# Vision mixer: convolution, pointwise gating, layer norm, bidirectional selective scan

A Trainium2 kernel in raw Bass, and a series of changes to it. Each change is traced through the code, then its result is given.

The kernel runs a convolution, a pointwise stage, a layer norm, a bidirectional selective scan and an output stage, each with its own SBUF and PSUM buffers. In `convolution`, SP loads two `xraw` buffers in turn, while the other engines build Toeplitz weights and evacuate PSUM. In `scan`, each pass runs over 24 units, and small side tasks (`conv`, `prep`, `norm`, `gate`, `slice_out`) are placed at fixed unit numbers beside the scan. These tasks share one PSUM tensor, `prep_ps`, of [128, 512] fp32, which is one bank: PE writes it, and ACT or DVE reads it before the next PE write. Every engine has its own instruction stream, so semaphores such as `prep_done`, `prep_out`, `gated`, `z_out` and `centred` carry all the order between them.

## The inputs

The reference program's inputs, by name, type and shape:

~~~text
x: float32 [8, 96, 64, 64]
L0_conv_plk_filter: float32 [96, 1, 17, 17]
L0_conv_bn1_gamma: float32 [96]
L0_conv_bn1_beta: float32 [96]
L0_conv_bn1_mean: float32 [96]
L0_conv_bn1_var: float32 [96]
L0_conv_pw_weight: float32 [96, 96]
L0_conv_bn2_gamma: float32 [96]
L0_conv_bn2_beta: float32 [96]
L0_conv_bn2_mean: float32 [96]
L0_conv_bn2_var: float32 [96]
L0_conv_se_w1: float32 [32, 96]
L0_conv_se_b1: float32 [32]
L0_conv_se_w2: float32 [96, 32]
L0_conv_se_b2: float32 [96]
L0_conv_gamma: float32 [1]
L1_conv_ln_g: float32 [96]
L1_conv_ln_b: float32 [96]
L1_conv_W_in: float32 [96, 384]
L1_conv_conv_w: float32 [192, 4]
L1_conv_conv_b: float32 [192]
L1_conv_W_xproj: float32 [192, 38]
L1_conv_W_dt: float32 [6, 192]
L1_conv_b_dt: float32 [192]
L1_conv_A_log: float32 [192, 16]
L1_conv_D: float32 [192]
L1_conv_W_out: float32 [192, 96]
~~~

## The kernel

This version passes the check below. Parts that the changes do not touch are left out, as marked.

~~~python
from contextlib import ExitStack
from functools import partial
import concourse.bass as bass
from concourse import mybir
F32 = mybir.dt.float32
BF16 = mybir.dt.bfloat16
ALU = mybir.AluOpType
ACT = mybir.ActivationFunctionType
AX_X = mybir.AxisListType.X
P = 128
B, C, H, W = 8, 96, 64, 64
L = H * W
BN_EPS = 1e-5
LN_EPS = 1e-5
K = 17
PAD = K // 2
XH = W // 2
SHIFTS = PAD + 1
CB = 4
BATCHES = C // CB
FCOLS = SHIFTS * 2
FROWS = 2 * K
CY, CX = 16, 4
ROWS = CY + 2 * PAD
CELLS = 2 * PAD // CX + 1
CELL = CELLS * CX
NCY = H // CY
NEAR = CELLS // 2
XC = W // CX
XP = XC + 2 * NEAR
YG = 4
NYG = CY // YG
DI = 192
HALF = DI // 2
DS = 16
DR = 6
DCONV = 4
T = 1024
SL = 512
NS = L // SL
CHUNKS = L // T
HALO = DCONV - 1
XN = T + 2 * HALO
GC = P // DS
UNITS = DI // GC
HU = UNITS // 2
QN = 32 // GC
ITERS = B * CHUNKS
EXP_LN = 6
LEAD = 8
POOL_UNITS = (2, 6, 10, 14, 18, 22)
def upper(ap):
    return ap.bitcast(BF16)[:, 1::2]
def upper3(ap):
    return ap.bitcast(BF16)[:, :, 1::2]
def wait(eng, sem, count, when=True):
    if when is True or not isinstance(when, (bool, int)) or when:
        eng.wait_ge(sem, count)
# ... lines 59 to 90 left out
def load_exp_ln(nc):
    nc.scalar.add_instruction(mybir.InstLoadActFuncSet(name=nc.get_next_instruction_name(), act_func_set_id=EXP_LN, ins=[], outs=[]))
def convolution(nc, d, hs):
    with ExitStack() as ctx:
        def sb(name, shape, dt=F32):
            return ctx.enter_context(nc.sbuf_tensor(name, shape, dt))
        def sem(name):
            return ctx.enter_context(nc.semaphore(name))
# ... lines 99 to 114 left out
        pw = [ctx.enter_context(nc.psum_tensor(f"pw{i}", [P, SL], F32)) for i in range(2)]
        pc = [ctx.enter_context(nc.psum_tensor(f"pc{i}", [P, SL], F32)) for i in range(CB)]
# ... lines 117 to 125 left out
        inside_set = sem("inside_set")
        raw_zero = sem("raw_zero")
        pads_zero = sem("pads_zero")
        x_ready = sem("x_ready")
        w_ready = sem("w_ready")
        w_evac = [sem(f"w_evac{i}") for i in range(2)]
        conv_done = [sem(f"conv_done{i}") for i in range(2)]
        h_evac = [sem(f"h_evac{i}") for i in range(CB)]
        NCONST = 3 + 3 + 4
        X_DMAS = 2 + 2 * 3
        with nc.Block() as block:
            @block.sync
            def _(sp):
                for i in range(3):
                    sp.dma_start(filt[i * FROWS:(i + 1) * FROWS, :], d["filter_cols"]).then_inc(const_in, 16)
                sp.dma_start(band_f[:, :], d["band"]).then_inc(const_in, 16)
                sp.dma_start(masks[:, :], d["split_masks"]).then_inc(const_in, 16)
                for i, name in enumerate(("gamma", "beta", "mean", "var")):
                    sp.dma_start(bnp[:, i, :], d["bn1_" + name].partition_broadcast(P)).then_inc(const_in, 16)
                rows = d["x_cols"].rearrange("(a y) c b x -> a y (c b x)", a=2)
                def load(buf, at):
                    cols = bass.ds(at, CB * B * XH)
                    def put(p, q, a, lo, n):
                        sp.dma_start(xraw[buf][p:p + n, q, :], rows[a, lo:lo + n, cols]).then_inc(x_in[buf], 16)
                    put(PAD, 0, 0, 0, ROWS)
                    put(ROWS + PAD, 0, 1, 0, 2 * PAD)
                    put(ROWS + 3 * PAD, 0, 1, 2 * PAD, PAD)
                    for q in range(1, NCY - 1):
                        lo = q * CY - PAD
                        sp.dma_start(xraw[buf][:, q, :], rows[:, lo:lo + ROWS, cols]).then_inc(x_in[buf], 16)
                    put(0, NCY - 1, 0, H - ROWS + PAD, 2 * PAD)
                    put(2 * PAD, NCY - 1, 0, H - PAD, PAD)
                    put(ROWS - PAD, NCY - 1, 1, H - ROWS, ROWS)
                sp.wait_ge(raw_zero, 1)
                for i in range(2):
                    load(i, i * CB * B * XH)
                with sp.Fori(0, BATCHES // 2) as i:
                    for par in range(2):
                        ch = (2 * i + par + 2) % BATCHES * CB
                        sp.wait_ge(x_ready, 2 * i + par + 1)
                        load(par, ch * (B * XH))
                for i in range(2):
                    sp.wait_ge(x_in[i], 16 * X_DMAS * (BATCHES // 2 + 1))
            @block.gpsimd
            def _(pool):
                for i in range(2):
                    nc.gpsimd.memset(xraw[i][:, 0, :], 0.0)
                    last = nc.gpsimd.memset(xraw[i][:, NCY - 1, :], 0.0)
                last.then_inc(raw_zero, 1)
                for i in range(2):
                    nc.gpsimd.memset(xpad[i][:, :, :, :, 0:NEAR], 0.0)
                    last = nc.gpsimd.memset(xpad[i][:, :, :, :, NEAR + XC:XP], 0.0)
                last.then_inc(pads_zero, 1)
                pool.wait_ge(wide_ready, 5)
                def take(s, buf):
                    nc.gpsimd.tensor_copy(part[buf][:, :, :], upper3(wide[:, :, bass.ds(s * (CB * CELL), CB * CELL)])).then_inc(part_ready, 1)
                take(0, 0)
                take(1, 1)
                with pool.Fori(0, BATCHES // 2) as i:
                    for par in range(2):
                        pool.wait_ge(w_ready, NYG * (2 * i + par + 1))
                        take(2 * i + par + 2, par)
            @block.scalar
            def _(act):
                act.wait_ge(const_in, 16 * (NCONST - 1))
                act.wait_ge(eps_set, 1)
                nc.scalar.activation(bnt[:, 0, :], bnp[:, 3, :], ACT.Sqrt, bias=eps[:, 0:1]).then_inc(bn_sqrt, 1)
                def evacuate_weights(s, buf, yg, batches_before):
                    bank = yg % 2
                    if batches_before is not None:
                        act.wait_ge(conv_done[buf], CB * batches_before)
                    act.wait_ge(w_ready, NYG * s + yg + 1)
                    src = pw[bank][:, 0:YG * CB * CELL].rearrange("p (y n o) -> p y n o", y=YG, o=CX)
                    to = toep[buf][:, :, yg * YG * CX:(yg + 1) * YG * CX].rearrange("p n (y o) -> p y n o", o=CX)
                    nc.scalar.copy(to, src).then_inc(w_evac[bank], 1)
                for yg in range(NYG):
                    evacuate_weights(0, 0, yg, None)
# ... lines 203 to 210 left out
            def _(dve):
# ... lines 212 to 216 left out
                for k in range(4):
                    nc.vector.memset(inside[ROWS * k:ROWS * k + PAD, 0:1], 0.0).then_inc(inside_set, 1)
                    nc.vector.memset(inside[ROWS * k:ROWS * (k + 1) - PAD, 1:2], 1.0).then_inc(inside_set, 1)
                dve.wait_ge(const_in, 16 * (NCONST - 1))
                f = filt[:, :]
# ... lines 222 to 233 left out
                for h in range(2):
                    to = wide[:, h, 0:C * CELL].rearrange("p (c s x o) -> p x c s o", c=C, x=2, o=2)
                    for xh in range(2):
                        cells = [s for s in range(CELLS) if 0 <= 2 * s + h - xh < SHIFTS]
                        k0 = 2 * cells[0] + h - xh
                        k1 = 2 * cells[-1] + h - xh
                        nc.vector.tensor_copy(to[:, xh, :, cells[0]:cells[-1] + 1, :], by_shift[:, :, k0:k1 + 1:2, :]).then_inc(wide_ready, 1)
                dve.wait_ge(bn_dve, 1)
                nc.vector.tensor_tensor(scale[:, 1, :], bnt[:, 1, :], bnp[:, 0, :], ALU.mult).then_inc(bn_dve, 1)
# ... lines 243 to 305 left out
def tap_rows():
    pieces = []
    for tap in range(DCONV):
        lo = 0
        while lo < C:
            j, at = divmod(tap * C + lo, P)
            hi = min(C, lo + P - at)
            pieces.append((tap, lo, hi, j, at))
            lo = hi
    return pieces
def channel_rows():
    return [(0, 0, 0, 0, HALF), (0, HALF, 1, 0, P - HALF), (1, 0, 1, P - HALF, HALF), (1, 64, 1, P - HALF, HALF)]
# ... lines 318 to 351 left out
def pointwise(nc, d, hs, gate, w):
    with ExitStack() as ctx:
        def sb(name, shape, dt=F32):
            return ctx.enter_context(nc.sbuf_tensor(name, shape, dt))
        def sem(name):
            return ctx.enter_context(nc.semaphore(name))
        HID = 32
        GROUPS = B * XH // 4
        GPB = GROUPS // B
# ... lines 361 to 380 left out
        pt = [ctx.enter_context(nc.psum_tensor(f"pt{i}", [P, SL], F32)) for i in range(2)]
        pp = [ctx.enter_context(nc.psum_tensor(f"pp{i}", [P, SL], F32)) for i in range(2)]
        ps = [ctx.enter_context(nc.psum_tensor(f"ps{i}", [P, SL], F32)) for i in range(2)]
# ... lines 384 to 402 left out
            def _(sp):
                for dst, src in loads:
                    sp.dma_start(dst, src).then_inc(p_in, 16)
                for b in range(B):
                    sp.wait_ge(gelu_done, GPB * (b + 1))
                    sp.dma_start(d["act_scr"][b], act_out[b % 2][:, :, :].rearrange("c y x -> c (y x)")).then_inc(g_out[b % 2], 16)
                for i in range(2):
                    sp.wait_ge(g_out[i], 16 * (B // 2))
            @block.gpsimd
            def _(pool):
                for dst, src in mixer.loads:
                    pool.dma_start(dst, src).then_inc(w_loaded, 16)
# ... lines 415 to 507 left out
def normalise(nc, d, gate, w):
    RING = 8
    NX = 4
    with ExitStack() as ctx:
        def sb(name, shape, dt=F32):
            return ctx.enter_context(nc.sbuf_tensor(name, shape, dt))
        def sem(name):
            return ctx.enter_context(nc.semaphore(name))
# ... lines 516 to 528 left out
        px = [ctx.enter_context(nc.psum_tensor(f"px{i}", [P, SL], F32)) for i in range(NX)]
        pv = [ctx.enter_context(nc.psum_tensor(f"pv{i}", [P, SL], F32)) for i in range(NX)]
# ... lines 531 to 547 left out
            def _(sp):
                sp.dma_start(averager[:, :], d["averager"]).then_inc(ln_const, 16)
                sp.dma_start(one[:, :], d["ident"][0:C, 0:C]).then_inc(ln_const, 16)
                sp.dma_start(lng[:, 0:1], d["ln_g"].unsqueeze(1)).then_inc(ln_const, 16)
                sp.dma_start(lng[:, 1:2], d["ln_b"].unsqueeze(1)).then_inc(ln_const, 16)
                def load(b, s):
                    r = s % RING
                    after(sp, added, NS * b + s - RING + 1)
                    sp.dma_start(h_in[:, r, :], d["act_scr"][b, :, s * SL:(s + 1) * SL]).then_inc(loaded[r], 16)
                    sp.dma_start(x_in[:, r, :], d["x_tok"][b, :, s * SL:(s + 1) * SL]).then_inc(loaded[r], 16)
                over_first(sp, (0, load))
                sp.wait_ge(ln_set, 1)
                sp.dma_start(xn[:, :, 0:HALO].rearrange("b c t -> c b t"), zero[:, :, :]).then_inc(halo, 16)
                sp.dma_start(xn[:, :, HALO + L:].rearrange("b c t -> c b t"), zero[:, :, :]).then_inc(halo, 16)
                sp.wait_ge(halo, 32)
                for r in range(RING):
                    sp.wait_ge(stored[r], 16 * (NS // RING))
# ... lines 565 to 589 left out
            def _(pe):
                pe.wait_ge(centrer_made, 1)
                def centre(b, s):
                    pe.wait_ge(added, NS * b + s + 1)
                    after(pe, scaled, NS * b + s - NX + 1)
                    nc.tensor.matmul(px[s % NX][0:C, :], centrer[:, :], x1[:, s % RING, :], start=True, stop=True).then_inc(centred, 1)
                def variance(b, s):
                    pe.wait_ge(squared, NS * b + s + 1)
                    after(pe, ln_ready, NS * b + s - NX + 1)
                    nc.tensor.matmul(pv[s % NX][0:C, :], averager[:, :], sq[:, s % RING, :], start=True, stop=True).then_inc(var_ready, 1)
                over_first(pe, (3, centre), (1, variance))
            @block.scalar
            def _(act):
                act.wait_ge(ln_set, 1)
                def square(b, s):
                    act.wait_ge(centred, NS * b + s + 1)
                    after(act, var_ready, NS * b + s - RING + 1)
                    nc.scalar.activation(sq[:, s % RING, :], px[s % NX][0:C, :], ACT.Square).then_inc(squared, 1)
                def invert(b, s):
                    r = s % RING
                    act.wait_ge(var_ready, NS * b + s + 1)
                    after(act, rs_ready, NS * b + s - RING + 1)
                    nc.scalar.activation(ln[:, r, :], pv[s % NX][0:C, :], ACT.Ln, bias=eps[:, 0:1]).then_inc(ln_ready, 1)
                    after(act, scaled, NS * b + s - RING + 1)
                    act.wait_ge(ln_ready, NS * b + s + 1)
                    nc.scalar.activation(rs[:, r, :], ln[:, r, :], ACT.Exp, scale=-0.5).then_inc(rs_ready, 1)
                def store(b, s):
                    act.wait_ge(affine, NS * b + s + 1)
                    act.dma_start(xn[b, :, HALO + s * SL:HALO + (s + 1) * SL], xo[:, s % RING, :]).then_inc(stored[s % RING], 16)
                over_first(act, (4, square), (2, invert), (0, store))
def scan(nc, d, w, gate_all):
    with ExitStack() as ctx:
        def sb(name, shape, dt=F32):
            return ctx.enter_context(nc.sbuf_tensor(name, shape, dt))
        def sem(name):
            return ctx.enter_context(nc.semaphore(name))
        def pair(name, make=None):
            return [(make or sem)(f"{name}{i}") for i in range(2)]
        DRIVE_LAG, SCAN_LAG, C_LAG = 1, 2, 3
        BY_POOL = POOL_UNITS
        POOL_QUADS = tuple(sorted({n % 8 // 2 for n in BY_POOL}))
        POOL_LEAD = 2
        NDA, NSLOT, NHR, NHC = 4, 3, 4, 6
        NBLK = SL // P
# ... lines 634 to 666 left out
        u_ps = [ctx.enter_context(nc.psum_tensor(f"u_ps{i}", [P, 2 * SL], F32)) for i in range(NSLOT)]
        y_ps = ctx.enter_context(nc.psum_tensor("y_ps", [P, SL], F32))
        prep_ps = ctx.enter_context(nc.psum_tensor("prep_ps", [P, SL], F32))
# ... lines 670 to 715 left out
        norm_stored = sem("norm_stored_first")
        CARRY_AT = 10
        SKIP_AT = 3
        NPREP = 10
        PART = (slice(0, SL), slice(SL, T), slice(T, T + SL))
        HALVES = (slice(0, T), slice(T, T + SL))
        SILU_AT = 0
        LOW_AT = 1
        DT_AT = (3, 4, 5)
        CONV_AT = ((13, 14, 14), (15, 16, 16), (17, 18, 18))
        SUM_AT = (7, 8, 9)
        U_AT = (10, 12)
        BSPLIT_AT = 5
        XN_AT = 0
        FIRST_LOAD_AT = 13
        BC_AT, B_RAW_AT, B_SPLIT_STORE_AT, STACK_AT = 4, 5, 7, 8
        B_AT = (11, 13)
        C_AT = (14, 16, 18, 20)
        DT_STORE_AT = (10, 12)
        U_STORE_AT = (12, 14)
        TAP_ROWS = tap_rows()
        NG = UNITS // 8
        SLICE_AT, Z_AT = 15, (21, 22)
        SUM_Y_AT, PROJECT_AT, RES_AT, OUT_STORE_AT = (0, 10), 11, 12, 13
        NORM_IN_AT, NORM_GATE_AT, CENTRE_AT, TOKENS_AT, SQUARE_AT, SCALE_AT = 5, 10, 12, 13, 14, 15
        TURN_AT, NORM_OUT_AT, NORM_STORE_AT = 20, 21, 22
        NORM_PASSES = 2 * (ITERS - CHUNKS)
        CHANNELS = (slice(0, SL), slice(SL, SL + SL // 2))
        SLICE_DMAS = 7
        Y_STORE_AT = tuple(8 * (g + 1) + 1 if g < NG - 1 else UNITS for g in range(NG))
        NPD = len(BY_POOL)
        NDD = UNITS - NPD
        def by_dve(n):
            return sum(1 for m in range(n) if m not in BY_POOL)
        def by_pool(n):
# ... lines 751 to 770 left out
        OUT_LAG = 2 * CHUNKS
        def slice_of(it):
            return it // CHUNKS - 1, (it + 1) % CHUNKS * T
        def norm_slice(it, dr):
            return it // CHUNKS + 1, it * 3 % CHUNKS * T + dr * SL
        def run(eng, *tasks):
            def ahead(kind, pn):
                for m in range(UNITS):
# ... lines 779 to 819 left out
        with nc.Block() as block:
            @block.sync
            def _(sp):
# ... lines 823 to 954 left out
                def slice_out(m, k, it, dr, norming):
                    if m == OUT_STORE_AT:
                        image, at = slice_of(it)
                        made, = ready(k + 1)
                        sp.wait_ge(res_ready, made)
                        sp.dma_start(d["out"][image, :, bass.ds(at + dr * SL, SL)], res[:, :]).then_inc(out_stored, 16)
# ... lines 961 to 974 left out
                LAST = 2 * ITERS
# ... lines 976 to 978 left out
                sp.wait_ge(slice_in, 16 * SLICE_DMAS * (LAST - OUT_LAG + 1))
                sp.wait_ge(out_stored, 16 * (LAST - OUT_LAG))
                sp.wait_ge(xn_in, 96 * (LAST + 2))
                sp.wait_ge(b_raw_in, 16 * (LAST + 1))
# ... lines 983 to 996 left out
            def _(pe):
                def front(u, n, it, dr):
                    if (was := earlier(DRIVE_LAG, u, n, it, dr)) is None:
                        return
# ... lines 1001 to 1007 left out
                    for i in range(2):
                        sl = slice(i * SL, (i + 1) * SL)
                        mm = nc.tensor.matmul(u_ps[nv % NSLOT][:, sl], w["spread"][:, q, :], upper(stack_b[drv][:, sl]), start=True, stop=True)
                    mm.then_inc(b_spread, 1)
                def back(m, p, it, dr):
                    if m == UNITS:
                        return
# ... lines 1015 to 1027 left out
                    if m % 8 == SKIP_AT:
                        for b in range(2):
                            for i in range(2):
# ... lines 1031 to 1035 left out
                                nc.tensor.matmul(y_ps[at:at + 32, :], w["skip"][rows, cols], xa[dr][rows, steps], start=False, stop=False)
                def conv(m, pn, it, dr, beside):
                    for g, j in ((g, j) for g in range(3) for j in range(3) if CONV_AT[g][j] == m):
                        if j == 0:
                            if g == 0:
                                pe.wait_ge(xn_in, 96 * (pn + 1))
                            wait(pe, prep_out, NPREP * pn + g, not isinstance(pn, int) or pn + g > 0)
                            if g == 0 and beside[1]:
                                pe.wait_ge(tokens_out, pn - 1)
                            elif g == 0 and beside[0]:
                                pe.wait_ge(res_ready, pn - 1 - OUT_LAG)
                        if g < 2:
                            mm = nc.tensor.matmul(prep_ps[:, :], w["conv"][:, j, 0:P], xn[:, j, PART[g]], start=(j == 0), stop=(j == 2))
# ... lines 1049 to 1052 left out
                        if j == 2:
                            mm.then_inc(prep_done, 1)
                def prep(m, pn, it, dr, beside):
                    if m == LOW_AT:
                        pe.wait_ge(silu_done, pn + 1)
                        pe.wait_ge(prep_out, NPREP * pn + 3)
                        if beside[0]:
                            pe.wait_ge(gated, 2 * (pn - 1 - OUT_LAG) + 1)
                        for s in range(2):
                            nc.tensor.matmul(prep_ps[64 * s:64 * s + 64, :], w["low"][:, 0, :], xa[dr][:, PART[s]], start=True, stop=False)
                        for s in range(2):
                            rows = slice(64 * s, 64 * s + 64)
                            mm = nc.tensor.matmul(prep_ps[rows, :], w["low"][rows, 1, :], xa[dr][rows, PART[2]], start=False, stop=True)
                        mm.then_inc(prep_done, 1)
                    if m in DT_AT:
                        g = DT_AT.index(m)
                        pe.wait_ge(prep_out, NPREP * pn + 4 + g)
                        if g < 2:
                            rows = slice(64 * g, 64 * g + DR)
                            mm = nc.tensor.matmul(prep_ps[:, :], w["dt"][rows, 0:P], low[rows, :], start=True, stop=True)
                        else:
                            for s in range(2):
                                rows = slice(64 * s, 64 * s + DR)
                                mm = nc.tensor.matmul(prep_ps[64 * s:64 * s + 64, :], w["dt"][rows, P:DI], low[rows, :], start=True, stop=True)
                        mm.then_inc(prep_done, 1)
                    if m in SUM_AT:
                        g = SUM_AT.index(m)
                        pe.wait_ge(prep_out, NPREP * pn + 7 + g)
                        pe.wait_ge(soft_step, 2 * (2 * pn + g // 2) + 2)
                        nc.tensor.matmul(prep_ps[:, :], w["ident"][:, :], soft[:, PART[g]], start=True, stop=False)
                        nc.tensor.matmul(prep_ps[:, :], w["ident"][:, :], dt_sb[:, PART[g]], start=False, stop=True).then_inc(prep_done, 1)
                def gate(m, k, it, dr, norming):
                    if m == Z_AT[0]:
                        pe.wait_ge(slice_in, 16 * SLICE_DMAS * (k + 1))
                        if norming:
                            pe.wait_ge(norm_out, k + OUT_LAG)
                        else:
                            pe.wait_ge(prep_out, NPREP * (k + OUT_LAG + 1) + 3)
                        nc.tensor.matmul(prep_ps[:, :], w["z"][:, 0:P], xz[:, :], start=True, stop=True).then_inc(z_made, 1)
                    if m == Z_AT[1]:
                        pe.wait_ge(z_out, 2 * k + 1)
                        for s in range(2):
                            mm = nc.tensor.matmul(prep_ps[64 * s:64 * s + 64, 0:SL // 2], w["z"][:, P:DI], xz[:, s * (SL // 2):(s + 1) * (SL // 2)],
                                                  start=True, stop=True)
                        mm.then_inc(z_made, 1)
                def slice_out(m, k, it, dr, norming):
                    for h in range(2):
                        if m == SUM_Y_AT[h]:
                            if h == 0:
                                pe.wait_ge(slice_in, 16 * SLICE_DMAS * (k + 1))
                                pe.wait_ge(z_out, 2 * (k + 1))
                            else:
                                pe.wait_ge(prep_out, NPREP * (k + OUT_LAG + 2))
                            to = prep_ps[:, 0:SL // (h + 1)]
                            nc.tensor.matmul(to, w["ident"][:, :], y_fwd[:, CHANNELS[h]], start=True, stop=False)
                            nc.tensor.matmul(to, w["ident"][:, :], y_bwd[:, CHANNELS[h]], start=False, stop=True).then_inc(y_sum, 1)
                    if m == PROJECT_AT:
                        pe.wait_ge(gated, 2 * k + 2)
                        for s in range(2):
                            cols = slice(s * (SL // 2), (s + 1) * (SL // 2))
                            nc.tensor.matmul(prep_ps[0:C, cols], w["out"][:, 0, :], y_bwd[:, cols], start=True, stop=False)
                            mm = nc.tensor.matmul(prep_ps[0:C, cols], w["out"][:, 1 + s, :], y_bwd[:, SL:], start=False, stop=True)
                        mm.then_inc(projected, 1)
                def norm(m, p, it, dr, slicing):
                    if m == CENTRE_AT:
                        pe.wait_ge(norm_in, 48 * (p + 1))
                        pe.wait_ge(centrer_gated, p + 1)
                        if slicing:
                            pe.wait_ge(res_ready, p - OUT_LAG + 1)
                        else:
                            pe.wait_ge(prep_out, NPREP * (p + 2))
                        for j in range(NBLK):
                            to, tok = prep_ps[:, j * C:(j + 1) * C], slice(j * P, (j + 1) * P)
                            nc.tensor.matmul(to, nh[:, tok], gated_centrer[:, :], start=True, stop=False)
                            mm = nc.tensor.matmul(to, nx[:, tok], w["centrer"][:, :], start=False, stop=True)
                        mm.then_inc(centred, 1)
                    if m == TURN_AT:
                        pe.wait_ge(tokens_scaled, p + 1)
                        pe.wait_ge(prep_out, NPREP * (p + 2) + 3)
                        for j in range(NBLK):
                            mm = nc.tensor.matmul(prep_ps[0:C, j * P:(j + 1) * P], ntok[:, j, :], w["ident"][:, :], start=True, stop=True)
                        mm.then_inc(turned_back, 1)
                run(pe, ("front", front), ("back", back), ("prep", prep), ("slice", slice_out), ("norm", norm), ("conv", conv), ("gate", gate))
            @block.scalar
            def _(act):
                def front(u, n, it, dr):
                    g, q, b = group(n)
                    by_pool_here = n in BY_POOL
# ... lines 1141 to 1148 left out
                    to = u_ps[n % NSLOT] if by_pool_here else decay[n % NDA]
                    nc.scalar.activation(to[:, :], dt_rep[r][:, b, :], ACT.Exp, scale=w["a"][:, col:col + 1]).then_inc(decay_ready, 1)
                    if n == CARRY_AT:
                        _, _, itv, drv = earlier(CARRY_AT + 1, u, n, it, dr)
                        at = drv * UNITS + (itv % CHUNKS) // (CHUNKS - 1) * ((2 - drv) * UNITS)
                        nc.scalar.copy(carry[:, drv, :], ends[:, :, :].rearrange("p d n -> p (d n)")[:, bass.ds(at, UNITS)]).then_inc(carried, 1)
                    if (was := earlier(NDA, u, n, it, dr)) is not None:
# ... lines 1156 to 1160 left out
                        nc.scalar.copy(ends[:, drv, nv:nv + 1], hring[nv % NHR][:, end:end + 1]).then_inc(kept, 1)
                def conv(m, pn, it, dr, beside):
                    for g in range(3):
                        if m == CONV_AT[g][-1] + 1:
                            wait(act, silu_done, pn, pn)
                            act.wait_ge(prep_done, NPREP * pn + g + 1)
                            nc.scalar.activation(xc[:, PART[g]], prep_ps[:, :], ACT.Identity,
                                                 bias=w["conv_b"][:, g // 2:g // 2 + 1]).then_inc(prep_out, 1)
                def prep(m, pn, it, dr, beside):
                    if m == SILU_AT:
                        wait(act, y_ready, NG * (pn - 1), pn)
                        wait(act, u_ready, 2 * (pn - 1), pn)
                        act.wait_ge(prep_out, NPREP * pn + 3)
                        nc.scalar.activation(xa[dr][:, :], xc[:, :], ACT.Silu).then_inc(silu_done, 1)
                        if beside[0]:
                            act.wait_ge(z_out, 2 * (pn - OUT_LAG))
                            nc.scalar.activation(z_sb[:, :], z_sb[:, :], ACT.Silu).then_inc(z_silu, 1)
                        load_exp_ln(nc)
                    if m == LOW_AT + 1:
                        act.wait_ge(prep_done, NPREP * pn + 4)
                        wait(act, bc_stored, 32 * pn, pn)
                        nc.scalar.copy(low[:, :], prep_ps[:, :]).then_inc(prep_out, 1)
                    if m - 1 in DT_AT:
                        g = DT_AT.index(m - 1)
                        h = g // 2
                        if g != 1:
                            wait(act, u_ready, 2 * (pn - 1) + h + 1, pn)
                            wait(act, dt_stored[h], 64 * pn, pn)
                            wait(act, u_stored[h], 64 * pn, pn)
                        act.wait_ge(prep_done, NPREP * pn + 5 + g)
                        nc.scalar.activation(soft[:, PART[g]], prep_ps[:, :], ACT.Abs, bias=w["dt_b"][:, h:h + 1])
                        nc.scalar.activation(dt_sb[:, PART[g]], prep_ps[:, :], ACT.Relu, bias=w["dt_b"][:, h:h + 1]).then_inc(prep_out, 1)
                        if g >= 1:
                            act.wait_ge(prep_out, NPREP * pn + 5 + g)
                            nc.scalar.activation(soft[:, HALVES[h]], soft[:, HALVES[h]], ACT.Exp, scale=-1.0).then_inc(soft_step, 1)
                            act.wait_ge(soft_step, 2 * (2 * pn + h) + 1)
                            nc.scalar.activation(soft[:, HALVES[h]], soft[:, HALVES[h]], ACT.Ln, bias=1.0).then_inc(soft_step, 1)
                    if m - 1 in SUM_AT:
                        g = SUM_AT.index(m - 1)
                        act.wait_ge(prep_done, NPREP * pn + 8 + g)
                        nc.scalar.copy(dt_sb[:, PART[g]], prep_ps[:, :]).then_inc(prep_out, 1)
                def back(n, p, it, dr):
                    if n == 0 or n % 8:
                        return
                    g = n // 8 - 1
                    act.wait_ge(summed, NHC + UNITS * p + n)
                    act.wait_ge(y_stored, 64 * (NG * p + g))
                    nc.scalar.copy(y_sb[:, :], y_ps[:, :]).then_inc(y_ready, 1)
                def gate(m, k, it, dr, norming):
                    if m == Z_AT[0] + 1:
                        wait(act, gated, 2 * k, k)
                        act.wait_ge(z_made, 2 * k + 1)
                        nc.scalar.copy(z_sb[:, 0:SL], prep_ps[:, :]).then_inc(z_out, 1)
                    if m == Z_AT[1] + 1:
                        act.wait_ge(z_made, 2 * k + 2)
                        nc.scalar.copy(z_sb[:, SL:], prep_ps[:, 0:SL // 2]).then_inc(z_out, 1)
                def slice_out(m, k, it, dr, norming):
                    if m == RES_AT:
                        act.wait_ge(projected, k + 1)
                        wait(act, out_stored, 16 * k, k)
                        nc.scalar.copy(res[:, :], prep_ps[0:C, :]).then_inc(res_ready, 1)
                def norm(m, p, it, dr, slicing):
                    if m == NORM_GATE_AT:
                        act.wait_ge(norm_in, 48 * (p + 1))
                        act.wait_ge(centred, p + 1)
                        nc.scalar.activation(gated_centrer[:, :], w["centrer"][:, :], ACT.Copy, scale=gate_now[:, 0:1]).then_inc(centrer_gated, 1)
                    if m == TOKENS_AT:
                        act.wait_ge(turned_back, p + 1)
                        act.wait_ge(centred, p + 2)
                        nc.scalar.copy(ntok[:, :, :], prep_ps[:, 0:NBLK * C].rearrange("p (j c) -> p j c", j=NBLK)).then_inc(tokens_out, 1)
                    if m == SQUARE_AT:
                        act.wait_ge(tokens_out, p + 1)
                        for j in range(NBLK):
                            mm = nc.scalar.activation(squares[:, j, :], ntok[:, j, :], ACT.Square, accum_out=nstat[:, 0, j:j + 1])
                        mm.then_inc(norm_step, 1)
                    if m == SCALE_AT:
                        act.wait_ge(norm_step, 3 * p + 1)
# ... lines 1238 to 1241 left out
                        for j in range(NBLK):
                            mm = nc.scalar.activation(ntok[:, j, :], ntok[:, j, :], ACT.Copy, scale=nstat[:, 2, j:j + 1])
                        mm.then_inc(tokens_scaled, 1)
                    if m == NORM_OUT_AT:
                        act.wait_ge(turned_back, p + 2)
                        act.wait_ge(norm_stored, 16 * (p + 1))
                        nc.scalar.activation(nout[:, :], prep_ps[0:C, :], ACT.Identity, bias=w["lng"][:, 1:2], scale=w["lng"][:, 0:1]).then_inc(norm_out, 1)
                act.wait_ge(zeroed, 1)
                load_exp_ln(nc)
                run(act, ("back", back), ("prep", prep), ("slice", slice_out), ("norm", norm), ("conv", conv), ("gate", gate), ("front", front))
            @block.vector
            def _(dve):
                nc.vector.memset(ends[:, 0:2, :], 0.0).then_inc(carried, 1)
                nc.vector.memset(carry[:, :, :], 0.0).then_inc(summed, NHC)
                nc.vector.memset(ends[:, 2, :], 0.0).then_inc(zeroed, 1)
                nc.vector.memset(neps[:, :], LN_EPS).then_inc(centred, 1)
                nc.vector.memset(ntok[:, 0, 0:1], 0.0).then_inc(turned_back, 1)
                nc.vector.memset(nout[:, 0:1], 0.0).then_inc(norm_stored, 16)
                dve.wait_ge(zeroed, 1)
# ... lines 1261 to 1270 left out
                def scan_unit(v, nv, itv, drv):
# ... lines 1272 to 1284 left out
                    nc.vector.tensor_tensor_scan(hring[nv % NHR][:, ::step], factor[:, ::step], term[:, ::step],
                                                 carry[:, drv, nv:nv + 1], ALU.mult, ALU.add).then_inc(scanned, 1)
                def front(u, n, it, dr):
                    if (was := earlier(DRIVE_LAG, u, n, it, dr)) is not None:
                        drive(*was)
                    if (was := earlier(SCAN_LAG, u, n, it, dr)) is not None:
                        scan_unit(*was)
                def slice_out(m, k, it, dr, norming):
                    for h in range(2):
                        if m == SUM_Y_AT[h]:
                            dve.wait_ge(y_sum, 2 * k + h + 1)
                            if h == 0:
                                dve.wait_ge(z_silu, k + 1)
                            nc.vector.tensor_tensor(y_bwd[:, CHANNELS[h]], prep_ps[:, 0:SL // (h + 1)], z_sb[:, CHANNELS[h]], ALU.mult).then_inc(gated, 1)
                run(dve, ("front", front), ("slice", slice_out))
            @block.gpsimd
            def _(pool):
                def drive(v, nv, itv, drv):
# ... lines 1303 to 1311 left out
                    nc.gpsimd.tensor_tensor(drive_p[k % 2][:, :], u_rep[r][:, b, :], b_rep[q][:, :], ALU.mult).then_inc(pool_drive, 1)
                def front(u, n, it, dr):
                    drive(*later(POOL_LEAD, u, n, it, dr))
                    if (was := earlier(C_LAG, u, n, it, dr)) is None:
# ... lines 1316 to 1322 left out
                    nc.gpsimd.tensor_tensor(hc[nv % NHC][:, :], hring[nv % NHR][:, :], c_rep[q][:, :],
                                            ALU.mult).then_inc(c_applied, 1)
                def prep(m, pn, it, dr, beside):
                    for h in range(2):
                        if m == U_AT[h]:
                            pool.wait_ge(prep_out, NPREP * pn + 9 + h)
                            pool.wait_ge(silu_done, pn + 1)
                            nc.gpsimd.tensor_tensor(soft[:, HALVES[h]], dt_sb[:, HALVES[h]], xa[dr][:, HALVES[h]], ALU.mult).then_inc(u_ready, 1)
# ... lines 1331 to 1336 left out
def output(nc, d):
    with ExitStack() as ctx:
        def sb(name, shape, dt=F32):
            return ctx.enter_context(nc.sbuf_tensor("last_" + name, shape, dt))
        def sem(name):
            return ctx.enter_context(nc.semaphore("last_" + name))
        R = 4
        NO = 4
# ... lines 1345 to 1353 left out
        pz = [ctx.enter_context(nc.psum_tensor(f"pz{i}", [P, 2 * SL], F32)) for i in range(2)]
        po = [ctx.enter_context(nc.psum_tensor(f"po{i}", [P, SL], F32)) for i in range(NO)]
# ... lines 1356 to 1366 left out
            def _(sp):
                sp.dma_start(w_z[:, :], d["w_in"][:, DI:2 * DI]).then_inc(o_weights, 16)
                sp.dma_start(w_out[:, :, :], d["w_out"]).then_inc(o_weights, 16)
                def load(s):
                    r = s % R
                    after(sp, y_sum, s - R + 1)
                    after(sp, z_made, s - R + 1)
                    sl = slice(s * SL, (s + 1) * SL)
                    for t, src in ((yf, d["y_scr"][0]), (yb, d["y_scr"][1])):
                        sp.dma_start(t[:, r, :, :], src[B - 1, :, sl].rearrange("(h c) t -> c h t", h=2)).then_inc(o_loaded[r], 16)
                    sp.dma_start(xz[:, r, :], d["xn_scr"][B - 1, :, HALO + s * SL:HALO + (s + 1) * SL]).then_inc(o_loaded[r], 16)
                over_last(sp, (0, load))
                for r in range(R):
                    sp.wait_ge(o_stored[r], 16 * (NS // R))
            @block.gpsimd
            def _(pool):
                def add(s):
                    r = s % R
                    pool.wait_ge(o_loaded[r], 48 * (s // R + 1))
                    after(pool, gated, s - R + 1)
                    nc.gpsimd.tensor_tensor(ys[:, r, :, :], yf[:, r, :, :], yb[:, r, :, :], ALU.add).then_inc(y_sum, 1)
                over_last(pool, (0, add))
            @block.tensor
            def _(pe):
                pe.wait_ge(o_weights, 32)
                def make_z(s):
                    pe.wait_ge(o_loaded[s % R], 48 * (s // R + 1))
                    after(pe, z_silu, s - 1)
                    for h in range(2):
                        last = nc.tensor.matmul(pz[s % 2][0:HALF, h * SL:(h + 1) * SL], w_z[:, h * HALF:(h + 1) * HALF],
                                                xz[:, s % R, :], start=True, stop=True)
                    last.then_inc(z_made, 1)
                def project(s):
                    pe.wait_ge(gated, s + 1)
                    after(pe, res_ready, s - NO + 1)
                    for h in range(2):
                        last = nc.tensor.matmul(po[s % NO][0:C, :], w_out[:, h, :], yg[:, s % R, h, :], start=(h == 0), stop=(h == 1))
                    last.then_inc(projected, 1)
                over_last(pe, (2, make_z), (0, project))
            @block.scalar
            def _(act):
                def gate(s):
                    act.wait_ge(z_made, s + 1)
                    after(act, gated, s - R + 1)
                    nc.scalar.activation(sz[:, s % R, :, :].rearrange("p h t -> p (h t)"), pz[s % 2][0:HALF, :], ACT.Silu).then_inc(z_silu, 1)
                def store(s):
                    r = s % R
                    act.wait_ge(projected, s + 1)
                    after(act, o_stored[r], 16 * (s // R))
                    nc.scalar.copy(res[:, r, :], po[s % NO][0:C, :]).then_inc(res_ready, 1)
                    act.wait_ge(res_ready, s + 1)
                    act.dma_start(d["out"][B - 1, :, s * SL:(s + 1) * SL], res[:, r, :]).then_inc(o_stored[r], 16)
                over_last(act, (3, gate), (0, store))
            @block.vector
            def _(dve):
                def multiply(s):
                    r = s % R
                    dve.wait_ge(y_sum, s + 1)
                    dve.wait_ge(z_silu, s + 1)
                    after(dve, projected, s - R + 1)
                    nc.vector.tensor_tensor(yg[:, r, :, :], ys[:, r, :, :], sz[:, r, :, :], ALU.mult).then_inc(gated, 1)
                over_last(dve, (0, multiply))
def mixer_weights(nc, ctx):
# ... lines 1430 to 1434 left out
    return {n: ctx.enter_context(nc.sbuf_tensor("w_" + n, s, t)) for n, (s, t) in shapes.items()}
def vision_mixer_kernel(nc, d):
    d["act_scr"] = nc.dram_tensor("act_scr", [B, C, L], F32, kind="Internal").ap()
    d["xn_scr"] = nc.dram_tensor("xn_scr", [B, C, L + 2 * HALO], F32, kind="Internal").ap()
    d["y_scr"] = [nc.dram_tensor(f"y_scr{i}", [B, DI, L], F32, kind="Internal").ap() for i in range(2)]
    d["dt_scr"] = [nc.dram_tensor(f"dt_scr{i}", [DI // 64, 32, 2, T], F32, kind="Internal").ap() for i in range(2)]
    d["u_scr"] = [nc.dram_tensor(f"u_scr{i}", [DI // 64, 32, 2, T], F32, kind="Internal").ap() for i in range(2)]
    d["split_scr"] = [nc.dram_tensor(f"split_scr{i}", [3, P, P], F32, kind="Internal").ap() for i in range(2)]
    d["bc_scr"] = [nc.dram_tensor(f"bc_scr{i}", [2 * DS, T], F32, kind="Internal").ap() for i in range(2)]
    with ExitStack() as ctx:
        w = mixer_weights(nc, ctx)
        with nc.sbuf_tensor("gate", [C, B], F32) as gate:
            with nc.sbuf_tensor("hs", [P, C * B * XH], F32) as hs:
# ... lines 1448 to 1506 left out
def kernel(**inputs):
# ... lines 1508 to 1512 left out
    for name, a in layout({k: np.asarray(v) for k, v in inputs.items()}).items():
        arrays["in_" + name] = a
        drams[name] = nc.dram_tensor("in_" + name, a.shape, mybir.dt.from_np(a.dtype), kind="ExternalInput").ap()
    drams["out"] = nc.dram_tensor("out", (B, C, L), F32, kind="ExternalOutput").ap()
# ... lines 1517 to 1520 left out
~~~

## The check

Each version is built for the chip and then run in the instruction-level simulator with its race detector on. The run must end, and the outputs must be finite and agree with the reference within bounds. A version can fail by a data race (a PSUM bank conflict among them), a semaphore race, a deadlock, NaN or inf, wrong values, a read of memory that it has not written, or a refusal by the build. The simulator fills memory that was never written with NaN and refuses most reads of bytes that still belong to an earlier tile.

## Change 1, to the kernel above

~~~diff
--- before.py
+++ after.py
@@ -132,7 +132,7 @@
         conv_done = [sem(f"conv_done{i}") for i in range(2)]
         h_evac = [sem(f"h_evac{i}") for i in range(CB)]
         NCONST = 3 + 3 + 4
-        X_DMAS = 2 + 2 * 3
+        X_DMAS = 2 * 3
         with nc.Block() as block:
             @block.sync
             def _(sp):
@@ -142,20 +142,19 @@
                 sp.dma_start(masks[:, :], d["split_masks"]).then_inc(const_in, 16)
                 for i, name in enumerate(("gamma", "beta", "mean", "var")):
                     sp.dma_start(bnp[:, i, :], d["bn1_" + name].partition_broadcast(P)).then_inc(const_in, 16)
-                rows = d["x_cols"].rearrange("(a y) c b x -> a y (c b x)", a=2)
+                rows = d["x_cols"].rearrange("r c b x -> r (c b x)")
                 def load(buf, at):
                     cols = bass.ds(at, CB * B * XH)
-                    def put(p, q, a, lo, n):
-                        sp.dma_start(xraw[buf][p:p + n, q, :], rows[a, lo:lo + n, cols]).then_inc(x_in[buf], 16)
-                    put(PAD, 0, 0, 0, ROWS)
-                    put(ROWS + PAD, 0, 1, 0, 2 * PAD)
-                    put(ROWS + 3 * PAD, 0, 1, 2 * PAD, PAD)
-                    for q in range(1, NCY - 1):
-                        lo = q * CY - PAD
-                        sp.dma_start(xraw[buf][:, q, :], rows[:, lo:lo + ROWS, cols]).then_inc(x_in[buf], 16)
-                    put(0, NCY - 1, 0, H - ROWS + PAD, 2 * PAD)
-                    put(2 * PAD, NCY - 1, 0, H - PAD, PAD)
-                    put(ROWS - PAD, NCY - 1, 1, H - ROWS, ROWS)
+                    n = ROWS - PAD
+                    for a in range(2):
+                        to = xraw[buf][ROWS * a:ROWS * (a + 1), :, :]
+                        q0, q1 = 1 - a, 2 - a
+                        first = H * a + q0 * CY - PAD
+                        sp.dma_start(to[:, q0:NCY:2, :], rows[first:first + 2 * ROWS, cols].rearrange("(q y) n -> y q n", q=2)).then_inc(x_in[buf], 16)
+                        first = H * a + q1 * CY - PAD
+                        sp.dma_start(to[:, q1, :], rows[first:first + ROWS, cols]).then_inc(x_in[buf], 16)
+                    sp.dma_start(xraw[buf][PAD:ROWS, 0, :], rows[0:n, cols]).then_inc(x_in[buf], 16)
+                    sp.dma_start(xraw[buf][ROWS:ROWS + n, NCY - 1, :], rows[2 * H - n:2 * H, cols]).then_inc(x_in[buf], 16)
                 sp.wait_ge(raw_zero, 1)
                 for i in range(2):
                     load(i, i * CB * B * XH)
@@ -722,7 +721,7 @@
         SILU_AT = 0
         LOW_AT = 1
         DT_AT = (3, 4, 5)
-        CONV_AT = ((13, 14, 14), (15, 16, 16), (17, 18, 18))
+        CONV_AT = ((15, 16, 16), (17, 18, 18), (19, 20, 20))
         SUM_AT = (7, 8, 9)
         U_AT = (10, 12)
         BSPLIT_AT = 5
@@ -735,10 +734,10 @@
         U_STORE_AT = (12, 14)
         TAP_ROWS = tap_rows()
         NG = UNITS // 8
-        SLICE_AT, Z_AT = 15, (21, 22)
-        SUM_Y_AT, PROJECT_AT, RES_AT, OUT_STORE_AT = (0, 10), 11, 12, 13
-        NORM_IN_AT, NORM_GATE_AT, CENTRE_AT, TOKENS_AT, SQUARE_AT, SCALE_AT = 5, 10, 12, 13, 14, 15
-        TURN_AT, NORM_OUT_AT, NORM_STORE_AT = 20, 21, 22
+        SLICE_AT, Z_AT = 15, (22, 23)
+        SUM_Y_AT, PROJECT_AT, RES_AT, OUT_STORE_AT = (0, 10), 12, 13, 14
+        NORM_IN_AT, NORM_GATE_AT, CENTRE_AT, TOKENS_AT, SQUARE_AT, SCALE_AT = 5, 10, (13, 14), 15, 16, 17
+        TURN_AT, NORM_OUT_AT, NORM_STORE_AT = 21, 22, 23
         NORM_PASSES = 2 * (ITERS - CHUNKS)
         CHANNELS = (slice(0, SL), slice(SL, SL + SL // 2))
         SLICE_DMAS = 7
@@ -1114,21 +1113,22 @@
                             mm = nc.tensor.matmul(prep_ps[0:C, cols], w["out"][:, 1 + s, :], y_bwd[:, SL:], start=False, stop=True)
                         mm.then_inc(projected, 1)
                 def norm(m, p, it, dr, slicing):
-                    if m == CENTRE_AT:
+                    if m == CENTRE_AT[0]:
                         pe.wait_ge(norm_in, 48 * (p + 1))
                         pe.wait_ge(centrer_gated, p + 1)
                         if slicing:
                             pe.wait_ge(res_ready, p - OUT_LAG + 1)
                         else:
                             pe.wait_ge(prep_out, NPREP * (p + 2))
-                        for j in range(NBLK):
+                    for j in range(NBLK):
+                        if m == CENTRE_AT[j // 2]:
                             to, tok = prep_ps[:, j * C:(j + 1) * C], slice(j * P, (j + 1) * P)
                             nc.tensor.matmul(to, nh[:, tok], gated_centrer[:, :], start=True, stop=False)
                             mm = nc.tensor.matmul(to, nx[:, tok], w["centrer"][:, :], start=False, stop=True)
-                        mm.then_inc(centred, 1)
+                            if j == NBLK - 1:
+                                mm.then_inc(centred, 1)
                     if m == TURN_AT:
                         pe.wait_ge(tokens_scaled, p + 1)
-                        pe.wait_ge(prep_out, NPREP * (p + 2) + 3)
                         for j in range(NBLK):
                             mm = nc.tensor.matmul(prep_ps[0:C, j * P:(j + 1) * P], ntok[:, j, :], w["ident"][:, :], start=True, stop=True)
                         mm.then_inc(turned_back, 1)
@@ -1211,10 +1211,10 @@
                         wait(act, gated, 2 * k, k)
                         act.wait_ge(z_made, 2 * k + 1)
                         nc.scalar.copy(z_sb[:, 0:SL], prep_ps[:, :]).then_inc(z_out, 1)
-                    if m == Z_AT[1] + 1:
+                def slice_out(m, k, it, dr, norming):
+                    if m == 0:
                         act.wait_ge(z_made, 2 * k + 2)
                         nc.scalar.copy(z_sb[:, SL:], prep_ps[:, 0:SL // 2]).then_inc(z_out, 1)
-                def slice_out(m, k, it, dr, norming):
                     if m == RES_AT:
                         act.wait_ge(projected, k + 1)
                         wait(act, out_stored, 16 * k, k)
@@ -1248,7 +1248,7 @@
                         nc.scalar.activation(nout[:, :], prep_ps[0:C, :], ACT.Identity, bias=w["lng"][:, 1:2], scale=w["lng"][:, 0:1]).then_inc(norm_out, 1)
                 act.wait_ge(zeroed, 1)
                 load_exp_ln(nc)
-                run(act, ("back", back), ("prep", prep), ("slice", slice_out), ("norm", norm), ("conv", conv), ("gate", gate), ("front", front))
+                run(act, ("back", back), ("slice", slice_out), ("prep", prep), ("norm", norm), ("conv", conv), ("gate", gate), ("front", front))
             @block.vector
             def _(dve):
                 nc.vector.memset(ends[:, 0:2, :], 0.0).then_inc(carried, 1)
~~~

The change loads x in six DMAs per buffer, moves the conv, norm, gate and slice steps to later units, moves the second z_sb copy into slice_out, and drops TURN's prep_out wait. Two things are to be checked: whether the second z_sb copy precedes ACT's z_out wait in prep, and whether turn-back matmuls write prep_ps only after ACT has read its third convolution result.

ACT's copy now stands in `slice_out` under `if m == 0:`. It waits for `z_made` 2k+2 and raises `z_out` to 2k+2. `prep` waits `act.wait_ge(z_out, 2 * (pn - OUT_LAG))`, and its slice index is k = pn - 1 - OUT_LAG, so it also asks for 2k+2. The new call lists `("slice", slice_out)` before `("prep", prep)`, so the copy precedes the wait.

The third convolution group issues on PE at units 19 and 20. ACT reads it at `CONV_AT[g][-1] + 1`, unit 21, after `prep_done` reaches 10pn+3. `TURN_AT` is 21 too. Its only remaining wait is `tokens_scaled`, raised by ACT at unit 17. PE's latest printed `prep_out` wait, before group 2 at unit 19, asks for 10pn+2, which covers the second read and not the third.

PE can therefore go from the third group straight into writing `prep_ps[0:C, ...]` while ACT reads all 128 partitions. The Trainium skill's page "PSUM — Partial Sum Buffer" calls two engines on one bank and quadrant a collision. The read and the write race.

Verdict: it fails with a data race.

Result: the version failed with a data race.

~~~text
PsumBankConflict: PSUM bank conflict (core 0): Activation READ(prep_ps) and the earlier PE WRITE(prep_ps) both use PSUM bank 7, partitions 0-31, and nothing orders them: the earlier instruction is PE instruction #2274 and engine Activation is only synchronized with PE instructions through #2264. Two engines may not access one 2048-byte PSUM bank within the same 32-partition quadrant at the same time, reads included and whether or not their bytes overlap (here partitions 0-95 on PE and 0-127 on Activation): the bank is one single-ported RAM per partition and the hardware does not arbitrate. On trn2 the NEFF runs to completion and NRT reports TRAINIUM_NC_ERROR_TYPE_PSUM_COLLISION (NRT_EXEC_COMPLETED_WITH_ERR, code 1004), a colliding read can return corrupted data and a colliding Activation or DVE write is mostly dropped; measured for every pairing of a PE write, an Activation read or write and a DVE read or write in one block, clean across quadrants and across banks. Order the two with a semaphore wait, or put them on different banks. (neuron-cc's scheduler fences such pairs, in a pass concourse does not run; Tile serializes the accesses to each PSUM bank.)
[cut]
~~~

## Change 2, to the kernel above

~~~diff
--- before.py
+++ after.py
@@ -736,8 +736,8 @@
         TAP_ROWS = tap_rows()
         NG = UNITS // 8
         SLICE_AT, Z_AT = 15, (21, 22)
-        SUM_Y_AT, PROJECT_AT, RES_AT, OUT_STORE_AT = (0, 10), 11, 12, 13
-        NORM_IN_AT, NORM_GATE_AT, CENTRE_AT, TOKENS_AT, SQUARE_AT, SCALE_AT = 5, 10, 12, 13, 14, 15
+        SUM_Y_AT, PROJECT_AT, RES_AT, OUT_STORE_AT = (0, 2), 10, 11, 12
+        NORM_IN_AT, NORM_GATE_AT, CENTRE_AT, TOKENS_AT, SQUARE_AT, SCALE_AT = 5, 10, (11, 12), 13, 14, 15
         TURN_AT, NORM_OUT_AT, NORM_STORE_AT = 20, 21, 22
         NORM_PASSES = 2 * (ITERS - CHUNKS)
         CHANNELS = (slice(0, SL), slice(SL, SL + SL // 2))
@@ -1067,6 +1067,8 @@
                     if m in DT_AT:
                         g = DT_AT.index(m)
                         pe.wait_ge(prep_out, NPREP * pn + 4 + g)
+                        if g == 0 and beside[0]:
+                            pe.wait_ge(gated, 2 * (pn - 1 - OUT_LAG) + 2)
                         if g < 2:
                             rows = slice(64 * g, 64 * g + DR)
                             mm = nc.tensor.matmul(prep_ps[:, :], w["dt"][rows, 0:P], low[rows, :], start=True, stop=True)
@@ -1102,19 +1104,20 @@
                                 pe.wait_ge(slice_in, 16 * SLICE_DMAS * (k + 1))
                                 pe.wait_ge(z_out, 2 * (k + 1))
                             else:
-                                pe.wait_ge(prep_out, NPREP * (k + OUT_LAG + 2))
+                                pe.wait_ge(prep_out, NPREP * (k + OUT_LAG + 1) + 4)
                             to = prep_ps[:, 0:SL // (h + 1)]
                             nc.tensor.matmul(to, w["ident"][:, :], y_fwd[:, CHANNELS[h]], start=True, stop=False)
                             nc.tensor.matmul(to, w["ident"][:, :], y_bwd[:, CHANNELS[h]], start=False, stop=True).then_inc(y_sum, 1)
                     if m == PROJECT_AT:
                         pe.wait_ge(gated, 2 * k + 2)
+                        pe.wait_ge(prep_out, NPREP * (k + OUT_LAG + 2))
                         for s in range(2):
                             cols = slice(s * (SL // 2), (s + 1) * (SL // 2))
                             nc.tensor.matmul(prep_ps[0:C, cols], w["out"][:, 0, :], y_bwd[:, cols], start=True, stop=False)
                             mm = nc.tensor.matmul(prep_ps[0:C, cols], w["out"][:, 1 + s, :], y_bwd[:, SL:], start=False, stop=True)
                         mm.then_inc(projected, 1)
                 def norm(m, p, it, dr, slicing):
-                    if m == CENTRE_AT:
+                    if m == CENTRE_AT[0]:
                         pe.wait_ge(norm_in, 48 * (p + 1))
                         pe.wait_ge(centrer_gated, p + 1)
                         if slicing:
~~~

The change moves the second y sum to unit 2, projects, evacuates res and centres one unit earlier, makes CENTRE_AT a pair, and revises PE's waits on gated and prep_out. Two things are to be checked: whether prep_ps passes from the low copy through the second y sum to the first dt matmul without overlap, and whether norm still issues all NBLK products before centred rises.

ACT's low copy at unit 2 raises `prep_out` to 10pn+4. With k = pn - 1 - OUT_LAG, the second y sum's new wait `NPREP * (k + OUT_LAG + 1) + 4` is that same count, so PE writes after the copy. DVE reads the sum after `y_sum` 2k+2 and raises `gated` to 2k+2. The first dt matmul at unit 3 waits `gated, 2 * (pn - 1 - OUT_LAG) + 2`, again 2k+2. Copy, sum, DVE read and dt write form one chain. The projection at unit 10 waits for `prep_out` 10(pn+1), which includes ACT's last sum copy, and centring waits for `res_ready`, or for `prep_out` 10(p+2) where no slice runs beside it.

`for j in range(NBLK):` still stands inside `if m == CENTRE_AT[0]:`, so all four blocks, eight matmuls, issue at unit 11. `mm.then_inc(centred, 1)` follows the loop and attaches to the last one. The Trainium skill's page "TensorE: Matmul & The Clock Gate" has matmuls complete in program order. DVE's `neps` memset gave `centred` its first count, so the token copy's p+2 at unit 13 requires this pass's products.

Verdict: it passes the check.

Result: the version passed the check.

## Change 3, on top of change 2

~~~diff
--- before.py
+++ after.py
@@ -722,7 +722,7 @@
         SILU_AT = 0
         LOW_AT = 1
         DT_AT = (3, 4, 5)
-        CONV_AT = ((13, 14, 14), (15, 16, 16), (17, 18, 18))
+        CONV_AT = ((14, 14, 15), (16, 16, 17), (18, 18, 19))
         SUM_AT = (7, 8, 9)
         U_AT = (10, 12)
         BSPLIT_AT = 5
@@ -1124,11 +1124,13 @@
                             pe.wait_ge(res_ready, p - OUT_LAG + 1)
                         else:
                             pe.wait_ge(prep_out, NPREP * (p + 2))
-                        for j in range(NBLK):
+                    for j in range(NBLK):
+                        if m == CENTRE_AT[j // 2]:
                             to, tok = prep_ps[:, j * C:(j + 1) * C], slice(j * P, (j + 1) * P)
                             nc.tensor.matmul(to, nh[:, tok], gated_centrer[:, :], start=True, stop=False)
                             mm = nc.tensor.matmul(to, nx[:, tok], w["centrer"][:, :], start=False, stop=True)
-                        mm.then_inc(centred, 1)
+                            if j == NBLK - 1:
+                                mm.then_inc(centred, 1)
                     if m == TURN_AT:
                         pe.wait_ge(tokens_scaled, p + 1)
                         pe.wait_ge(prep_out, NPREP * (p + 2) + 3)
~~~

The change spreads the centring products over the two units of CENTRE_AT and moves the convolution matmuls to units 14 through 19. Two things are to be checked: whether prep_ps stays untouched between the two centring units with centred raised only after the last product, and whether ACT's third convolution read of prep_ps ends before the turn-back matmuls of unit 20 write it.

`CENTRE_AT[j // 2]` gives unit 11 for j = 0 and 1, and unit 12 for j = 2 and 3. PE's wait for `res_ready` or `prep_out` stands at unit 11, before the first product. Between the two units PE's other writers of `prep_ps` are idle: `prep` ends at 9, `slice_out` uses 0, 2 and 10, `conv` starts at 14 and `gate` at 21. ACT's res copy at unit 11 is behind the `res_ready` wait, and DVE reads only at 0 and 2. On PE `centred` rises only at `j == NBLK - 1`, j = 3. Each block closes its own start/stop pair, so a later start cannot break an open sum.

The third group takes units 18, 18 and 19, and ACT reads it at `CONV_AT[g][-1] + 1`, unit 20, raising `prep_out` to 10pn+3. PE's turn-back at unit 20 waits `prep_out, NPREP * (p + 2) + 3`; beside norm p, pn is p+2, so the counts agree. ACT's read waits for `prep_done` from unit 19 and for `silu_done`, which ACT itself raised earlier, so the two waits form no circle. The turn-back writes come after the read.

Verdict: it passes the check.

Result: the version passed the check.

## Change 4, on top of change 3

~~~diff
--- before.py
+++ after.py
@@ -132,7 +132,7 @@
         conv_done = [sem(f"conv_done{i}") for i in range(2)]
         h_evac = [sem(f"h_evac{i}") for i in range(CB)]
         NCONST = 3 + 3 + 4
-        X_DMAS = 2 + 2 * 3
+        X_DMAS = 2 * 3
         with nc.Block() as block:
             @block.sync
             def _(sp):
@@ -142,20 +142,19 @@
                 sp.dma_start(masks[:, :], d["split_masks"]).then_inc(const_in, 16)
                 for i, name in enumerate(("gamma", "beta", "mean", "var")):
                     sp.dma_start(bnp[:, i, :], d["bn1_" + name].partition_broadcast(P)).then_inc(const_in, 16)
-                rows = d["x_cols"].rearrange("(a y) c b x -> a y (c b x)", a=2)
+                rows = d["x_cols"].rearrange("r c b x -> r (c b x)")
                 def load(buf, at):
                     cols = bass.ds(at, CB * B * XH)
-                    def put(p, q, a, lo, n):
-                        sp.dma_start(xraw[buf][p:p + n, q, :], rows[a, lo:lo + n, cols]).then_inc(x_in[buf], 16)
-                    put(PAD, 0, 0, 0, ROWS)
-                    put(ROWS + PAD, 0, 1, 0, 2 * PAD)
-                    put(ROWS + 3 * PAD, 0, 1, 2 * PAD, PAD)
-                    for q in range(1, NCY - 1):
-                        lo = q * CY - PAD
-                        sp.dma_start(xraw[buf][:, q, :], rows[:, lo:lo + ROWS, cols]).then_inc(x_in[buf], 16)
-                    put(0, NCY - 1, 0, H - ROWS + PAD, 2 * PAD)
-                    put(2 * PAD, NCY - 1, 0, H - PAD, PAD)
-                    put(ROWS - PAD, NCY - 1, 1, H - ROWS, ROWS)
+                    n = ROWS - PAD
+                    for a in range(2):
+                        to = xraw[buf][ROWS * a:ROWS * (a + 1), :, :]
+                        q0, q1 = 1 - a, 2 - a
+                        first = H * a + q0 * CY - PAD
+                        sp.dma_start(to[:, q0:NCY:2, :], rows[first:first + 2 * ROWS, cols].rearrange("(q y) n -> y q n", q=2)).then_inc(x_in[buf], 16)
+                        first = H * a + q1 * CY - PAD
+                        sp.dma_start(to[:, q1, :], rows[first:first + ROWS, cols]).then_inc(x_in[buf], 16)
+                    sp.dma_start(xraw[buf][PAD:ROWS, 0, :], rows[0:n, cols]).then_inc(x_in[buf], 16)
+                    sp.dma_start(xraw[buf][ROWS:ROWS + n, NCY - 1, :], rows[2 * H - n:2 * H, cols]).then_inc(x_in[buf], 16)
                 sp.wait_ge(raw_zero, 1)
                 for i in range(2):
                     load(i, i * CB * B * XH)
@@ -722,7 +721,7 @@
         SILU_AT = 0
         LOW_AT = 1
         DT_AT = (3, 4, 5)
-        CONV_AT = ((14, 14, 15), (16, 16, 17), (18, 18, 19))
+        CONV_AT = ((13, 14, 14), (15, 16, 16), (17, 18, 18))
         SUM_AT = (7, 8, 9)
         U_AT = (10, 12)
         BSPLIT_AT = 5
~~~

The change replaces the x loads with six DMAs per buffer, two of them covering two row groups each, and starts the convolution matmuls at unit 13 again. Two things are to be checked: whether the DMAs fill every needed xraw row and put other rows only where inside masks them, and whether conv writes prep_ps only after the tokens_out copy has read it.

Half a owns partitions 32a to 32a+31, and window q needs y from 16q-8. For a = 0, `rows[first:first + 2 * ROWS, cols]` starts at 8: q 1 gets 8–39 and q 3 gets 40–71. The single load gives q 2 rows 24–55. For a = 1, flat row 56 starts q 0 (56–87) and q 2 (88–119), and q 1 gets 72–103. The last two DMAs put rows 0–23 at partitions 8–31 of q 0, and 104–127 at 32–55 of q 3. Foreign rows land only in q 3 partitions 24–31, outside the range where `inside` column 1 is set to 1.0, and q 0 partitions 32–39, where column 0 is set to 0.0. Partitions 0–7 of q 0 and 56–63 of q 3 keep their memset zeros. The loads of the kernel above put foreign rows in the same two places and left the same partitions zero. Six DMAs match `X_DMAS`.

`conv` starts at unit 13 beside norm p = pn - 2 and waits `tokens_out, pn - 1`, which is p+1. ACT's copy at unit 13 raises it, needing `centred` p+2 from unit 12 and `turned_back` p+1, which was raised before this pass. The convolution write follows that read.

Verdict: it passes the check.

Result: the version passed the check.
